# A change to a kernel

A Trainium2 kernel in Tile for eight cores. Each change is traced through the code before it is run; then its result is given, and at the end why.

## The reference

~~~python
import numpy as np
import jax
import jax.numpy as jnp
def _softmax(x, axis=-1):
    return jax.nn.softmax(x, axis=axis)
def _gelu(x):
    return jax.nn.gelu(x, approximate=True)
def _silu(x):
    return jax.nn.silu(x)
def _sigmoid(x):
    return jax.nn.sigmoid(x)
def _layernorm(x, axis=-1, eps=1e-05):
    m = jnp.mean(x, axis=axis, keepdims=True)
    v = jnp.var(x, axis=axis, keepdims=True)
    return (x - m) / jnp.sqrt(v + eps)
def _scatter_add(tgt, idx, src, axis=0):
    return tgt.at[idx].add(src)
def _segment_sum(src, seg, n):
    return jax.ops.segment_sum(src, seg, n)
kernel_name = 'mk_rec_standalone_d1_rec_r8_7e6605'
def setup_float32(seed: int=0):
    np.random.seed(seed)
    _w = jnp.asarray
    def _rec_inputs():
        import jax
        import jax.numpy as jnp
        _rk = jax.random.key(0)
        r_emb_inputs = 7.22013e-05 + 1.00017 * jax.random.normal(jax.random.fold_in(_rk, 1), (2048, 16, 256), jnp.float32)
        return r_emb_inputs
    r_emb_inputs = _rec_inputs()
    def _L0_rec_setup():
        import jax, jax.numpy as jnp
        import numpy as np
        NUM_FIELDS = 16
        EMBED = 256
        BATCH = 256
        NUM_PAIRS = NUM_FIELDS * (NUM_FIELDS - 1) // 2
        key = jax.random.key(0)
        k1, k2, k3 = jax.random.split(key, 3)
        emb_inputs = jax.random.normal(k1, (BATCH, NUM_FIELDS, EMBED), dtype=jnp.float32)
        bound = 1.0 / np.sqrt(NUM_PAIRS)
        weight = jax.random.uniform(k2, (NUM_PAIRS, EMBED, EMBED), dtype=jnp.float32, minval=-bound, maxval=bound)
        bias = jax.random.uniform(k3, (NUM_PAIRS, EMBED), dtype=jnp.float32, minval=-bound, maxval=bound)
        return {'emb_inputs': emb_inputs, 'weight': weight, 'bias': bias}
    _L0_rec_all = _L0_rec_setup()
    _L0_rec_in = {k: v for k, v in _L0_rec_all.items() if k in ('weight', 'bias')}
    del _L0_rec_all
    return {'r_emb_inputs': r_emb_inputs, 'L0_rec_weight': _L0_rec_in['weight'], 'L0_rec_bias': _L0_rec_in['bias']}
def reference_float32(r_emb_inputs, L0_rec_weight, L0_rec_bias):
    import jax
    import jax.numpy as jnp
    def _L0_rec_ref(emb_inputs, weight, bias):
        import jax, jax.numpy as jnp
        import numpy as np
        NUM_FIELDS = 16
        EMBED = 256
        BATCH = 256
        NUM_PAIRS = NUM_FIELDS * (NUM_FIELDS - 1) // 2
        row_idx, col_idx = np.triu_indices(NUM_FIELDS, k=1)
        p = emb_inputs[:, row_idx]
        q = emb_inputs[:, col_idx]
        out = jnp.einsum('bpe,pef->bpf', p, weight) * q + bias
        return out
    y = _L0_rec_ref(r_emb_inputs, L0_rec_weight, L0_rec_bias)
    return y
_drawn_inputs = setup_float32
def setup_float32(seed=0):
    import zlib
    import numpy as np
    out = dict(_drawn_inputs(seed))
    spreads = {}
    factors = {}
    for name, (base, spread) in spreads.items():
        noise = np.random.default_rng([zlib.crc32(name.encode()), seed]).standard_normal(out[name].shape)
        drawn = base * np.exp(spread * noise) if base else spread * noise
        out[name] = jnp.asarray(drawn.astype(out[name].dtype))
    for name, factor in factors.items():
        out[name] = (out[name] * factor).astype(out[name].dtype)
    return out
def setup_inputs():
    return {k: jnp.asarray(v).astype(jnp.bfloat16) for k, v in setup_float32(0).items()}
def reference(**inputs):
    out = reference_float32(**{k: v.astype(jnp.float32) for k, v in inputs.items()})
    return jax.tree.map(lambda v: v.astype(jnp.bfloat16), out)
~~~

## The kernel

This version passes the check below.

~~~python
import concourse.bass as bass
from concourse import mybir
from concourse.libnrt import (
    PhysicalAddress,
    get_dma_mask_from_physical,
    logical_to_physical_core_id,
)
from concourse.masks import make_identity
F, E, P = 16, 256, 128
PAIRS = [(i, j) for i in range(F) for j in range(i + 1, F)]
NP = len(PAIRS)
BT = 2
CH = 8
ROUNDS = [(0, 2), (2, 6)] + [(p, CH) for p in range(8, NP, CH)]
NR = len(ROUNDS)
NW = 4
BF = mybir.dt.bfloat16
F32 = mybir.dt.float32
MUL, ADD = mybir.AluOpType.mult, mybir.AluOpType.add
NARM = 256
FEEDER = {0: 2, 1: 3}
FED = {2: 0, 3: 1}
def input_shard_spec():
    return {"r_emb_inputs": (("core_a", "core_b", "hbm"), None, None)}
def segments(p0, n):
    out = []
    for p in range(p0, p0 + n, 2):
        (i0, j0), (i1, j1) = PAIRS[p], PAIRS[p + 1]
        out.append((p, [(0, 2, i0, j0)] if i0 == i1 else [(0, 1, i0, j0), (1, 1, i1, j1)]))
    return out
def part(tile, n):
    return tile[:, : BT * n * E]
def blocks(ap):
    return ap.rearrange("p (b n e) -> p b n e", b=BT, e=E)
def kernel(tc, ins, outs):
    nc = tc.nc
    x, w, bias = ins["r_emb_inputs"], ins["L0_rec_weight"], ins["L0_rec_bias"]
    out = outs[0]
    POOL, SP = mybir.EngineType.Pool, mybir.EngineType.SP
    with (
        tc.sbuf_pool(name="const", bufs=1) as const,
        tc.sbuf_pool(name="res", bufs=3) as rpool,
        tc.sbuf_pool(name="tmp", bufs=4) as tpool,
        tc.psum_pool(name="ps", bufs=4) as ps,
        tc.psum_pool(name="psb", bufs=2) as psb,
        tc.psum_pool(name="pst", bufs=2) as pst,
    ):
        bias_sb = const.tile([NP, E], BF, name="bias_sb")
        xs = const.tile([P, BT, F, E], BF, name="xs")
        xT = const.tile([P, F - 1, 2, BT * P], BF, name="xT")
        heads = [const.tile([P, BT * ROUNDS[0][1] * E], BF, name=f"head{p}") for p in range(1, 8)]
        slots = [const.tile([P, BT * CH * E], BF, name=f"slot{p}") for p in range(1, 8)]
        wt = [const.tile([P, CH * 2 * E], BF, name=f"wt{k}") for k in range(NW)]
        wv = [t[:].rearrange("p (n k f) -> p n k f", k=2, f=E) for t in wt]
        ident = const.tile([P, P], BF, name="ident")
        xv = x.rearrange("(b p) f e -> p b f e", p=P)
        def load_x(eng, f0, f1):
            eng.dma_start(out=xs[:, :, f0:f1], in_=xv[:, :, f0:f1])
        def load_w(eng, slot, p0, n, at=0):
            eng.dma_start(
                out=wv[slot][:, at : at + n],
                in_=w[p0 : p0 + n].rearrange("n (p k) f -> p n k f", k=2),
            )
        load_x(nc.sync, 0, 3)
        load_w(nc.scalar, 0, 0, 2)
        nc.scalar.dma_start(out=bias_sb[:], in_=bias[:, :])
        load_x(nc.sync, 3, 9)
        load_w(nc.scalar, 0, 2, 6, at=2)
        load_x(nc.sync, 9, F)
        make_identity(nc, ident[:])
        done_T = set()
        def transpose_field(i):
            if i in done_T:
                return
            done_T.add(i)
            pt = pst.tile([P, 2, BT * P], BF, name="pt")
            for b in range(BT):
                v = xs[:, b, i].rearrange("p (e k) -> p k e", k=2)
                for k in range(2):
                    nc.tensor.transpose(pt[:, k, b * P : (b + 1) * P], v[:, k], ident[:])
            nc.scalar.copy(xT[:, i], pt[:])
        def compute(p0, n, res):
            ws, w0 = (0, p0) if p0 < CH else ((p0 // CH) % NW, 0)
            for p, segs in segments(p0, n):
                for _, _, i, _ in segs:
                    transpose_field(i)
                r = p - p0
                bp = psb.tile([P, 2, E], F32, name="bp")
                for h in range(2):
                    nc.tensor.matmul(
                        bp[:, h],
                        lhsT=ident[:NP, p + h : p + h + 1].broadcast_to([NP, P]),
                        rhs=bias_sb[:],
                        start=True,
                        stop=True,
                    )
                bb = tpool.tile([P, 2, E], BF, name="bb")
                nc.scalar.copy(bb[:], bp[:])
                for b in range(BT):
                    acc = ps.tile([P, 2, E], F32, name="acc")
                    for o, m, i, j in segs:
                        for k in range(2):
                            nc.tensor.matmul(
                                acc[:, o : o + m],
                                lhsT=xT[:, i, k, b * P : (b + 1) * P],
                                rhs=wv[ws][:, w0 + r + o : w0 + r + o + m, k],
                                start=k == 0,
                                stop=k == 1,
                            )
                    t = tpool.tile([P, 2, E], BF, name="t")
                    for o, m, i, j in segs:
                        nc.vector.tensor_tensor(
                            t[:, o : o + m], acc[:, o : o + m], xs[:, b, j : j + m], MUL
                        )
                    nc.vector.tensor_tensor(res[:, b, r : r + 2], t[:], bb[:], ADD)
        with tc.collective(
            replica_groups=[list(range(8))],
            shared_outs=[s[:] for s in heads + slots + wt],
            sems=7 + 7 + NW + 1 + NW,
        ) as cc:
            hsem, rsem, wsem = cc.sems[:7], cc.sems[7:14], cc.sems[14 : 14 + NW]
            credit, wcredit = cc.sems[14 + NW], cc.sems[15 + NW :]
            for c, (p0, n) in enumerate(ROUNDS):
                res = rpool.tile([P, BT * CH * E], BF, name="res")
                compute(p0, n, blocks(part(res, n)))
                land, lsem = (heads, hsem) if c == 0 else (slots, rsem)
                for arm in tc.SwitchCoreId([POOL, SP], n=NARM):
                    lg = arm.logical
                    rank, first = lg % 8, lg - lg % 8
                    def target(r):
                        dst = logical_to_physical_core_id(first + r, arm.node_id_4, trn_type="TRN2")
                        pa = PhysicalAddress.from_phys(dst)
                        return pa, get_dma_mask_from_physical(arm.pa.phys, dst)
                    def send(r, dst, src, sem):
                        pa, mask = target(r)
                        cc.remote_dma(
                            dst, src, remote_sem=sem, pid=pa.pnc, routing_id=pa.rid, dma_engine_mask=mask
                        )
                    def signal(r, sem, release):
                        pa, mask = target(r)
                        cc.remote_sem_update(
                            sem, pid=pa.pnc, routing_id=pa.rid, dma_engine_mask=mask & -mask, release=release
                        )
                    if rank not in FEEDER:
                        for k in [1, 2, 3] if c == 0 else [c + 3]:
                            if k * CH < NP:
                                load_w(nc.sync, k % NW, k * CH, CH)
                    if rank == 0:
                        for r in range(8):
                            src = part(res if r == 0 else land[r - 1], n)
                            if r:
                                cc.wait_inc(lsem[r - 1], 16 if r < 4 else 8, acquire=[src])
                            row = r * BT * P
                            nc.sync.dma_start(
                                out=out[row : row + BT * P, p0 : p0 + n, :].rearrange(
                                    "(b p) n e -> p b n e", p=P
                                ),
                                in_=blocks(src),
                            )
                    elif c >= 2:
                        cc.wait_inc(
                            credit, 1, acquire_for_writing=[slots[rank - 1][:]], block_collective=True
                        )
                    if rank:
                        send(0, part(land[rank - 1], n), part(res, n), lsem[rank - 1])
                    for k in [1, 2] if c == 0 else [c + 2]:
                        if k * CH >= NP:
                            continue
                        if rank in FED:
                            if rank == 3 and k >= NW:
                                cc.wait_inc(wcredit[k % NW], 1, acquire_for_writing=[wt[k % NW][:]], block_collective=True)
                            send(FED[rank], wt[k % NW][:], wt[k % NW][:], wsem[k % NW])
                        if rank in FEEDER:
                            cc.wait_inc(wsem[k % NW], 16, acquire=[wt[k % NW][:]])
                    done_k = c - 1
                    if rank == 0 and c >= 1 and c + 1 < NR:
                        for r in range(1, 8):
                            rel = [slots[r - 1][:]]
                            if r == 2:
                                rel.append(wt[done_k % NW][:])
                            signal(r, credit, rel)
                    if rank == 1 and c >= 1 and (done_k + NW) * CH < NP:
                        signal(3, wcredit[done_k % NW], [wt[done_k % NW][:]])
~~~

## The check

Each version is built for the chip and then run in the instruction-level simulator with its race detector on. The run must end, and the outputs must be finite and agree with the reference within bounds. A version can fail by a data race, a semaphore race, a deadlock, NaN or inf, wrong values, a read of memory that it has not written, or a refusal by the build. The simulator fills memory that was never written with NaN and refuses most reads of bytes that still belong to an earlier tile. Tile gives a tile its slot at its first write; tiles of one tag take their slots in the order in which the code first writes them, while other ready work may be reordered; a deadlock over slots is found when the kernel is built. The race detector takes semaphore waits and drains, with what follows from them, as order. Queue order serves between TensorE's matmuls and transposes, except in the row-tile case below; on another engine it does not order a compute instruction's write after an earlier compute instruction's read, whatever the distance. It also counts as data races, when nothing orders them, two engines on one PSUM bank and 32-partition quadrant, reads included; two matmuls from different row tiles of one tiling mode into one bank and quadrant; and two Pool instructions in which different Q7 cores both read or both write the same 16 partitions, the cores being counted from each operand's start partition. A wait on an engine's compute instruction covers its earlier compute instructions. Most reads of SBUF or PSUM bytes last written under another tensor's name are refused, padding included.

## Change 1, to the kernel above

~~~diff
--- before.py
+++ after.py
@@ -1,4 +1,3 @@
-import concourse.bass as bass
 from concourse import mybir
 from concourse.libnrt import (
     PhysicalAddress,
@@ -10,16 +9,17 @@
 PAIRS = [(i, j) for i in range(F) for j in range(i + 1, F)]
 NP = len(PAIRS)
 BT = 2
-CH = 8
-ROUNDS = [(0, 2), (2, 6)] + [(p, CH) for p in range(8, NP, CH)]
+CH = 4
+ROUNDS = [(0, 2), (2, 2)] + [(p, CH) for p in range(4, NP, CH)]
 NR = len(ROUNDS)
-NW = 4
+NS = 3
+NW = 8
+AHEAD = 6
+NL = 3
 BF = mybir.dt.bfloat16
 F32 = mybir.dt.float32
 MUL, ADD = mybir.AluOpType.mult, mybir.AluOpType.add
 NARM = 256
-FEEDER = {0: 2, 1: 3}
-FED = {2: 0, 3: 1}
 def input_shard_spec():
     return {"r_emb_inputs": (("core_a", "core_b", "hbm"), None, None)}
 def segments(p0, n):
@@ -28,8 +28,6 @@
         (i0, j0), (i1, j1) = PAIRS[p], PAIRS[p + 1]
         out.append((p, [(0, 2, i0, j0)] if i0 == i1 else [(0, 1, i0, j0), (1, 1, i1, j1)]))
     return out
-def part(tile, n):
-    return tile[:, : BT * n * E]
 def blocks(ap):
     return ap.rearrange("p (b n e) -> p b n e", b=BT, e=E)
 def kernel(tc, ins, outs):
@@ -39,34 +37,42 @@
     POOL, SP = mybir.EngineType.Pool, mybir.EngineType.SP
     with (
         tc.sbuf_pool(name="const", bufs=1) as const,
-        tc.sbuf_pool(name="res", bufs=3) as rpool,
+        tc.sbuf_pool(name="res", bufs=4) as rpool,
         tc.sbuf_pool(name="tmp", bufs=4) as tpool,
         tc.psum_pool(name="ps", bufs=4) as ps,
         tc.psum_pool(name="psb", bufs=2) as psb,
         tc.psum_pool(name="pst", bufs=2) as pst,
     ):
         bias_sb = const.tile([NP, E], BF, name="bias_sb")
-        xs = const.tile([P, BT, F, E], BF, name="xs")
+        cuts = [0, 3, 9, F]
+        xs = [
+            [const.tile([P, f1 - f0, E], BF, name=f"x{b}_{f0}") for f0, f1 in zip(cuts, cuts[1:])]
+            for b in range(BT)
+        ]
         xT = const.tile([P, F - 1, 2, BT * P], BF, name="xT")
-        heads = [const.tile([P, BT * ROUNDS[0][1] * E], BF, name=f"head{p}") for p in range(1, 8)]
-        slots = [const.tile([P, BT * CH * E], BF, name=f"slot{p}") for p in range(1, 8)]
+        slots = [
+            [const.tile([P, BT * CH * E], BF, name=f"slot{p}_{s}") for s in range(NS)]
+            for p in range(1, 8)
+        ]
+        w0 = const.tile([P, ROUNDS[0][1], 2, E], BF, name="w0")
         wt = [const.tile([P, CH * 2 * E], BF, name=f"wt{k}") for k in range(NW)]
-        wv = [t[:].rearrange("p (n k f) -> p n k f", k=2, f=E) for t in wt]
         ident = const.tile([P, P], BF, name="ident")
-        xv = x.rearrange("(b p) f e -> p b f e", p=P)
-        def load_x(eng, f0, f1):
-            eng.dma_start(out=xs[:, :, f0:f1], in_=xv[:, :, f0:f1])
-        def load_w(eng, slot, p0, n, at=0):
-            eng.dma_start(
-                out=wv[slot][:, at : at + n],
-                in_=w[p0 : p0 + n].rearrange("n (p k) f -> p n k f", k=2),
-            )
-        load_x(nc.sync, 0, 3)
-        load_w(nc.scalar, 0, 0, 2)
-        nc.scalar.dma_start(out=bias_sb[:], in_=bias[:, :])
-        load_x(nc.sync, 3, 9)
-        load_w(nc.scalar, 0, 2, 6, at=2)
-        load_x(nc.sync, 9, F)
+        def field(b, j, n=1):
+            s = max(k for k in range(3) if cuts[k] <= j)
+            n = min(n, cuts[s + 1] - j)
+            return xs[b][s][:, j - cuts[s] : j - cuts[s] + n], n
+        def wview(c):
+            if c == 0:
+                return w0[:]
+            n = ROUNDS[c][1]
+            return wt[(c - 1) % NW][:, : n * 2 * E].rearrange("p (n k f) -> p n k f", k=2, f=E)
+        def wflat(c):
+            return wt[(c - 1) % NW][:, : ROUNDS[c][1] * 2 * E]
+        def load_x(eng, b, s):
+            eng.dma_start(out=xs[b][s][:], in_=x[b * P : (b + 1) * P, cuts[s] : cuts[s + 1]])
+        def load_w(eng, c):
+            p0, n = ROUNDS[c]
+            eng.dma_start(out=wview(c), in_=w[p0 : p0 + n].rearrange("n (p k) f -> p n k f", k=2))
         make_identity(nc, ident[:])
         done_T = set()
         def transpose_field(i):
@@ -75,12 +81,13 @@
             done_T.add(i)
             pt = pst.tile([P, 2, BT * P], BF, name="pt")
             for b in range(BT):
-                v = xs[:, b, i].rearrange("p (e k) -> p k e", k=2)
+                v = field(b, i)[0][:, 0].rearrange("p (e k) -> p k e", k=2)
                 for k in range(2):
                     nc.tensor.transpose(pt[:, k, b * P : (b + 1) * P], v[:, k], ident[:])
             nc.scalar.copy(xT[:, i], pt[:])
-        def compute(p0, n, res):
-            ws, w0 = (0, p0) if p0 < CH else ((p0 // CH) % NW, 0)
+        def compute(c, res):
+            p0, n = ROUNDS[c]
+            wv = wview(c)
             for p, segs in segments(p0, n):
                 for _, _, i, _ in segs:
                     transpose_field(i)
@@ -103,53 +110,95 @@
                             nc.tensor.matmul(
                                 acc[:, o : o + m],
                                 lhsT=xT[:, i, k, b * P : (b + 1) * P],
-                                rhs=wv[ws][:, w0 + r + o : w0 + r + o + m, k],
+                                rhs=wv[:, r + o : r + o + m, k],
                                 start=k == 0,
                                 stop=k == 1,
                             )
                     t = tpool.tile([P, 2, E], BF, name="t")
                     for o, m, i, j in segs:
-                        nc.vector.tensor_tensor(
-                            t[:, o : o + m], acc[:, o : o + m], xs[:, b, j : j + m], MUL
-                        )
+                        while m:
+                            q, d = field(b, j, m)
+                            nc.vector.tensor_tensor(t[:, o : o + d], acc[:, o : o + d], q, MUL)
+                            o, m, j = o + d, m - d, j + d
                     nc.vector.tensor_tensor(res[:, b, r : r + 2], t[:], bb[:], ADD)
         with tc.collective(
             replica_groups=[list(range(8))],
-            shared_outs=[s[:] for s in heads + slots + wt],
-            sems=7 + 7 + NW + 1 + NW,
+            shared_outs=[t[:] for s in slots for t in s] + [t[:] for t in wt],
+            sems=7 * NS + NW + NS + NL,
         ) as cc:
-            hsem, rsem, wsem = cc.sems[:7], cc.sems[7:14], cc.sems[14 : 14 + NW]
-            credit, wcredit = cc.sems[14 + NW], cc.sems[15 + NW :]
+            rsem = [cc.sems[r * NS : (r + 1) * NS] for r in range(7)]
+            wsem = cc.sems[7 * NS : 7 * NS + NW]
+            credit, lsem = cc.sems[7 * NS + NW : -NL], cc.sems[-NL:]
+            def announce_w(c):
+                cc.wait_inc(wsem[(c - 1) % NW], 16, acquire=[wflat(c)])
+            load_x(nc.sync, 0, 0)
+            load_x(nc.scalar, 1, 0)
+            load_w(nc.sync, 0)
+            nc.scalar.dma_start(out=bias_sb[:], in_=bias[:, :])
+            load_x(nc.sync, 0, 1)
+            load_x(nc.scalar, 1, 1)
+            for arm in tc.SwitchCoreId([POOL, SP], n=NARM):
+                for c in range(1, AHEAD):
+                    if arm.logical % 8 == 0:
+                        announce_w(c)
+                    else:
+                        load_w(nc.sync, c)
+            load_x(nc.sync, 0, 2)
+            load_x(nc.scalar, 1, 2)
+            sent = {}
             for c, (p0, n) in enumerate(ROUNDS):
-                res = rpool.tile([P, BT * CH * E], BF, name="res")
-                compute(p0, n, blocks(part(res, n)))
-                land, lsem = (heads, hsem) if c == 0 else (slots, rsem)
-                for arm in tc.SwitchCoreId([POOL, SP], n=NARM):
+                size = BT * n * E
+                full = rpool.tile([P, BT * CH * E], BF, name="res")
+                res = full[:, :size]
+                compute(c, blocks(res))
+                s = c % NS
+                for a, arm in enumerate(tc.SwitchCoreId([POOL, SP], n=NARM)):
                     lg = arm.logical
                     rank, first = lg % 8, lg - lg % 8
                     def target(r):
                         dst = logical_to_physical_core_id(first + r, arm.node_id_4, trn_type="TRN2")
                         pa = PhysicalAddress.from_phys(dst)
                         return pa, get_dma_mask_from_physical(arm.pa.phys, dst)
+                    def note(inc, buf=None):
+                        entry = sent.setdefault((a, c), [0, []])
+                        entry[0] += inc
+                        if buf is not None:
+                            entry[1].append(buf)
+                    def drained(k):
+                        inc, held = sent.pop((a, k), (0, []))
+                        if inc:
+                            cc.wait_inc(lsem[k % NL], inc, acquire_for_writing=held, block_collective=True)
                     def send(r, dst, src, sem):
                         pa, mask = target(r)
                         cc.remote_dma(
-                            dst, src, remote_sem=sem, pid=pa.pnc, routing_id=pa.rid, dma_engine_mask=mask
+                            dst,
+                            src,
+                            remote_sem=sem,
+                            local_sem=lsem[c % NL],
+                            pid=pa.pnc,
+                            routing_id=pa.rid,
+                            dma_engine_mask=mask,
                         )
+                        note(mask.bit_count(), src)
                     def signal(r, sem, release):
                         pa, mask = target(r)
                         cc.remote_sem_update(
-                            sem, pid=pa.pnc, routing_id=pa.rid, dma_engine_mask=mask & -mask, release=release
+                            sem,
+                            local_sem=lsem[c % NL],
+                            pid=pa.pnc,
+                            routing_id=pa.rid,
+                            dma_engine_mask=mask & -mask,
+                            release=release,
                         )
-                    if rank not in FEEDER:
-                        for k in [1, 2, 3] if c == 0 else [c + 3]:
-                            if k * CH < NP:
-                                load_w(nc.sync, k % NW, k * CH, CH)
+                        note(1)
                     if rank == 0:
-                        for r in range(8):
-                            src = part(res if r == 0 else land[r - 1], n)
+                        if c + AHEAD < NR:
+                            announce_w(c + AHEAD)
+                        order = range(8) if c < 2 else [*range(1, 8), 0]
+                        for r in order:
+                            src = res if r == 0 else slots[r - 1][s][:, :size]
                             if r:
-                                cc.wait_inc(lsem[r - 1], 16 if r < 4 else 8, acquire=[src])
+                                cc.wait_inc(rsem[r - 1][s], 16 if r < 4 else 8, acquire=[src])
                             row = r * BT * P
                             nc.sync.dma_start(
                                 out=out[row : row + BT * P, p0 : p0 + n, :].rearrange(
@@ -157,27 +206,27 @@
                                 ),
                                 in_=blocks(src),
                             )
-                    elif c >= 2:
-                        cc.wait_inc(
-                            credit, 1, acquire_for_writing=[slots[rank - 1][:]], block_collective=True
-                        )
-                    if rank:
-                        send(0, part(land[rank - 1], n), part(res, n), lsem[rank - 1])
-                    for k in [1, 2] if c == 0 else [c + 2]:
-                        if k * CH >= NP:
-                            continue
-                        if rank in FED:
-                            if rank == 3 and k >= NW:
-                                cc.wait_inc(wcredit[k % NW], 1, acquire_for_writing=[wt[k % NW][:]], block_collective=True)
-                            send(FED[rank], wt[k % NW][:], wt[k % NW][:], wsem[k % NW])
-                        if rank in FEEDER:
-                            cc.wait_inc(wsem[k % NW], 16, acquire=[wt[k % NW][:]])
-                    done_k = c - 1
-                    if rank == 0 and c >= 1 and c + 1 < NR:
-                        for r in range(1, 8):
-                            rel = [slots[r - 1][:]]
-                            if r == 2:
-                                rel.append(wt[done_k % NW][:])
-                            signal(r, credit, rel)
-                    if rank == 1 and c >= 1 and (done_k + NW) * CH < NP:
-                        signal(3, wcredit[done_k % NW], [wt[done_k % NW][:]])
+                        drained(c - 2)
+                        if c + NS < NR:
+                            for r in range(1, 8):
+                                rel = [slots[r - 1][s][:, :size]]
+                                if r == 1 and c:
+                                    rel.append(wflat(c))
+                                signal(r, credit[s], rel)
+                    else:
+                        if c + AHEAD < NR:
+                            load_w(nc.sync, c + AHEAD)
+                        dst = slots[rank - 1][s][:, :size]
+                        if c >= NS:
+                            cc.wait_inc(
+                                credit[s], 1, acquire_for_writing=[slots[rank - 1][s][:]], block_collective=True
+                            )
+                        drained(c - 2)
+                        send(0, dst, res, rsem[rank - 1][s])
+                        if rank == 1:
+                            for k in {0: [1, 2, 3], 1: [4, 5, 6]}.get(c, [c + 5]):
+                                if k < NR:
+                                    send(0, wflat(k), wflat(k), wsem[(k - 1) % NW])
+                    if c == NR - 1:
+                        drained(c - 1)
+                        drained(c)
~~~

### Trace

1. Hunks in order.
 - The `bass` import goes.
 - `CH=4`. `ROUNDS` is (0,2), (2,2), then 29 rounds of 4, so `NR=31`. `NS=3`, `AHEAD=6`, `NL=3` are new and `NW` goes from 4 to 8; FEEDER/FED and `part` go.
 - `res` has 4 buffers of half the size. `xs` splits into six tiles by batch and cut. `slots` becomes 7x3 tiles, `heads` go, `w0` is new, `wt` has 8 half-size tiles.
 - `field`, `wview`, `wflat`, `load_x`, `load_w` replace the old helpers. `compute` takes the round; the multiply is split at cuts.
 - Semaphores: `rsem` 21, `wsem` 8, `credit` 3, `lsem` 3, 35 in all. Loads move into the collective, with an opening switch.
 - Sends and signals get `local_sem`; `note` and `drained` count it. Rank 0 receives weights from rank 1 only; all others load their own. Credits are per slot; `wcredit` goes.

2. Names and space. No printed line still uses `bass.`, `part`, `heads` or FEEDER. SBUF per partition in bytes: bias 512, x 16384, xT 15360, slots 21x4096=86016, w0 2048, wt 32768, ident 256, res 16384, tmp 8192. The sum is 177920, about 174 KiB, below the roughly 208 KiB the Trainium skill gives as usable. PSUM stays 4+2+2 banks.

3. Does `field` split correctly? Cuts are 0,3,9,16. For `j=2, m=2`: s=0, n=min(2,1)=1, so q is x fields 2:3 and d=1; then o=1, m=1, j=3, s=1, field 3. For j=14: s=2, n=min(2,2)=2, indices 5:7. Shapes [P,d,E] match `t[:, o:o+d]` and the acc slice. The transpose takes `[0][:, 0]`, a [P,E] AP, so the rearrange holds. x rows `b*P:(b+1)*P` equal the old "(b p)" view. Every field's load is traced before its readers, including cut 2 after the opening switch. Closed by `o, m, j = o + d, m - d, j + d`.

4. Weight indices. `wview(0)` is `w0`, loaded on every rank. Round 1 uses wt0 (half), round 8 wt7, round 9 wt0, round 30 wt5. Non-zero ranks load 1..5 first, then c+6 for c=0..24: 6..30, all covered. At round c the load overwrites slot (c-3)%8, last read by round c-2, whose matmuls are traced earlier on the same core, so the scheduler orders the DMA after them. In `compute`, `wv[:, r+o : r+o+m, k]` has r of 0 or 2 within n of 2 or 4.

5. Rank 0's weights. Rank 1 sends 1,2,3 at round 0, 4,5,6 at 1, then c+5: 7 at round 2, 30 at round 25. Weight 6 is loaded by round 0's arm, weight 7 by round 1's, so each source is written before its send. Rank 0 announces 1..5, then 6..30, one wait of 16 per send. Rank 1 to rank 0 delivers 16, as `16 if r < 4 else 8` in the passing kernel counts that same path.

6. Can rank 1 overwrite a weight slot that rank 0 still reads? At round c it writes slot (c+4)%8, used by rank 0's round c-3. Before that it waits `credit[c % 3]`, signalled by rank 0's round c-3 with `rel.append(wflat(c))`. At c=4, weight 9 into wt0: credit of round 1 releases wt0. At c=3, weight 8 into wt7 is that slot's first use, so the absence of a release at round 0 is harmless. At c=25, weight 30: credit of round 22 releases wt5, last read by round 22. The wait names only `slots[0][s]`, not wt; is the send held behind it? `block_collective=True` asks that later collective operations wait, and the passing kernel's rank 2 relies on that flag: its credit carried a wt release but its wait named only slots. Closed on that reading.

7. Landing slots and their semaphores. Rank r sends round c into `slots[r-1][c%3]`. From c=3 it waits for one credit; rank 0 signals for c=0..27, giving 28 signals and 28 waits for 3..30. The release names the bytes the output DMA reads, so the signal follows its completion. Round 0 uses 1024 elements and round 3 writes 2048, but only the released half was in use. The second increment of an `rsem` follows rank 0's wait on the first through the credit. A second credit on the same s follows rank 0's receipt of round c+3, sent after that rank consumed the first. The `wsem` of weight k+8 is sent at round k+3, after the credit of round k, which follows announce k at round k-6.

8. Local semaphores. Rank 1 at round 0 sends res plus three weights: 4x16=64 on `lsem[0]`, drained at round 2. From round 2 on it is 32 per round. Ranks 4..7 give 8, if the mask has one bit per engine that increments; that matches the remote counts 16 and 8. Rank 0 has 7 signals of one bit each, total 7. `lsem[c%3]` is next incremented at c+3, after `drained(c)` at c+2 with `block_collective=True`. At the last round: 28, 29, 30 on senders; rank 0's last signals, round 27, are drained at 29, and the later pops return zero and skip. No partial total is waited on.

9. Source reuse. res of round c is rewritten at c+4; the drain at c+2 acquires it, so the slot's release covers the remote read. Rank 1's wt source of weight k, sent at k-5, drained at k-3, is reloaded at round k+2. Does acquiring wt for writing spoil weights still to be read by matmuls of round k? The passing kernel's rank 3 acquires wt that way and then sends those very bytes, so the contents survive.

10. Deadlock. Rank 0's announce at round c waits for weight c+6, sent by rank 1 in round c+1, which needs the credit of rank 0's round c-2, already issued. The opening announces need rank 1's rounds 0 and 1, which need no credit. Rank 1's res buffer for c+1 needs the drain of c-3 in round c-1, whose count needs only its own sends to finish. `make_identity` is traced before the opening waits, so Pool is not blocked ahead of it. Output DMAs on rank 0 that read the landing slots depend on arrivals of the same round. The res ring of 4 against a drain distance of 2 leaves a slot free, so no build-time slot cycle appears.

11. Engine legality. The new vector multiply has one PSUM and one SBUF input, both from partition 0; the Trainium skill's rule of at most one PSUM tensor input per VectorE instruction holds. PSUM banks and matmul flags are unchanged.

12. Forecast. No fault was met. The riskiest access is rank 1's remote write into rank 0's wt slot, closed by the round c-3 credit that releases `wflat(c)` and by `block_collective=True`. What remains uncertain is how `local_sem` counts increments and how an empty acquire list on rank 0 is taken; neither is shown to fail. A pass is expected.

Verdict before the run: it passes the check (chance of passing: 77 in 100).

### Result

The version passed the check.

## Why change 1 passed

A near version failed with a semaphore race:

~~~text
concourse.bass_interp.WorkerRaceCondition: Worker process crashed during simulation: 2 (exit code 1), 6 (exit code 1)
Worker 2 raised bass_rust.SemaphoreRace: SP (I-197455) waits for semaphore $147 DMAHOSTGEN2_88 >= 31, which can be met part-way through Pool (I-1505) (incremented it to 16), Pool (I-2803) (incremented it to 32): on hardware the wait may pass before all of it has landed.
(The other workers' errors are in this exception's `raised`, and on stderr.)
~~~

From that version to this one (the hunks that bear on the fault; 2 others are left out):

~~~diff
--- before.py
+++ after.py
@@ -16,4 +16,5 @@
 NW = 8
 AHEAD = 6
+NL = 3
 BF = mybir.dt.bfloat16
 F32 = mybir.dt.float32
@@ -124,9 +125,9 @@
             replica_groups=[list(range(8))],
             shared_outs=[t[:] for s in slots for t in s] + [t[:] for t in wt],
-            sems=7 * NS + NW + NS,
+            sems=7 * NS + NW + NS + NL,
         ) as cc:
             rsem = [cc.sems[r * NS : (r + 1) * NS] for r in range(7)]
             wsem = cc.sems[7 * NS : 7 * NS + NW]
-            credit = cc.sems[7 * NS + NW :]
+            credit, lsem = cc.sems[7 * NS + NW : -NL], cc.sems[-NL:]
             def announce_w(c):
                 cc.wait_inc(wsem[(c - 1) % NW], 16, acquire=[wflat(c)])
@@ -158,14 +160,36 @@
                         pa = PhysicalAddress.from_phys(dst)
                         return pa, get_dma_mask_from_physical(arm.pa.phys, dst)
+                    def note(inc, buf=None):
+                        entry = sent.setdefault((a, c), [0, []])
+                        entry[0] += inc
+                        if buf is not None:
+                            entry[1].append(buf)
+                    def drained(k):
+                        inc, held = sent.pop((a, k), (0, []))
+                        if inc:
+                            cc.wait_inc(lsem[k % NL], inc, acquire_for_writing=held, block_collective=True)
                     def send(r, dst, src, sem):
                         pa, mask = target(r)
                         cc.remote_dma(
-                            dst, src, remote_sem=sem, pid=pa.pnc, routing_id=pa.rid, dma_engine_mask=mask
+                            dst,
+                            src,
+                            remote_sem=sem,
+                            local_sem=lsem[c % NL],
+                            pid=pa.pnc,
+                            routing_id=pa.rid,
+                            dma_engine_mask=mask,
                         )
+                        note(mask.bit_count(), src)
                     def signal(r, sem, release):
                         pa, mask = target(r)
                         cc.remote_sem_update(
-                            sem, pid=pa.pnc, routing_id=pa.rid, dma_engine_mask=mask & -mask, release=release
+                            sem,
+                            local_sem=lsem[c % NL],
+                            pid=pa.pnc,
+                            routing_id=pa.rid,
+                            dma_engine_mask=mask & -mask,
+                            release=release,
                         )
+                        note(1)
                     if rank == 0:
                         if c + AHEAD < NR:
@@ -183,4 +207,5 @@
                                 in_=blocks(src),
                             )
+                        drained(c - 2)
                         if c + NS < NR:
                             for r in range(1, 8):
@@ -197,4 +222,5 @@
                                 credit[s], 1, acquire_for_writing=[slots[rank - 1][s][:]], block_collective=True
                             )
+                        drained(c - 2)
                         send(0, dst, res, rsem[rank - 1][s])
                         if rank == 1:
@@ -202,2 +228,5 @@
                                 if k < NR:
                                     send(0, wflat(k), wflat(k), wsem[(k - 1) % NW])
+                    if c == NR - 1:
+                        drained(c - 1)
+                        drained(c)
~~~

The easiest place to break was completion of the sends on the sender's own side. In the printed code, `send` and `signal` count each round on `local_sem=lsem[c % NL]`. `note` sums that round's increments, and `drained(c - 2)` waits for exactly that sum.

With `NL = 3`, round c's semaphore is next used in round c+3, after `drained(c)` in round c+2. `block_collective=True` makes that a Pool wait which holds later sends, so each threshold is the whole of what can have been counted. `held` gives the source buffers whose later writes wait.

The near version passes no `local_sem`. Its message names one semaphore, `DMAHOSTGEN2_88`, raised by Pool I-1505 to 16 and by Pool I-2803 to 32, while SP I-197455 waits for 31. The two Pool instructions are likely rank 1's sends of successive rounds; which SP access waits, and why 31, is not printed. 31 lies inside the second Pool instruction's increments, from 16 to 32.

The deciding rule comes from the message: a threshold met part-way through a DMA does not prove that all has landed. The Trainium skill (DMA: Bandwidth & Descriptors) gives the chip side: two DMAs in flight on one semaphore can satisfy a wait early.

The trace in hindsight. The forecast was right. Step 8 decided it: one semaphore per round, whole totals, drained before reuse. Step 12 ranked a weight write as riskiest instead.

False: step 7, "announce k at round k-6": weights 1..5 are announced in the opening switch. Step 8, "From round 2 on it is 32 per round": rounds 26 to 30 send only res, 16. Step 9, "sent at k-5": weights 1..3 go in round 0, 4 and 5 in round 1, drained in rounds 2 and 3, still before reload. Step 10, "announce at round c waits for weight c+6": without `block_collective` the wait_inc executes nothing; later reads and writes of the acquired bytes wait. For the same reason the "opening waits" of step 10 could not have blocked Pool, wherever `make_identity` was traced.

The pass settles the doubts about `local_sem` counts and the empty list, in the simulator only. Step 9 closed by analogy with the passing kernel.

To carry over. When remote sends are added or made more frequent, check the sender's own completion semaphore too: every wait on it should need the whole total of the sends it counts, with the increments of later sends ordered after the wait or after the increments it counts.
